# A change to a kernel

A Trainium2 kernel in raw Bass. Each change is traced through the code before it is run; then its result is given, and at the end why.

## The reference

~~~python
import numpy as np
import jax
import jax.numpy as jnp
def _softmax(x, axis=-1):
    return jax.nn.softmax(x, axis=axis)
def _gelu(x):
    return jax.nn.gelu(x, approximate=True)
def _silu(x):
    return jax.nn.silu(x)
def _sigmoid(x):
    return jax.nn.sigmoid(x)
def _layernorm(x, axis=-1, eps=1e-05):
    m = jnp.mean(x, axis=axis, keepdims=True)
    v = jnp.var(x, axis=axis, keepdims=True)
    return (x - m) / jnp.sqrt(v + eps)
def _scatter_add(tgt, idx, src, axis=0):
    return tgt.at[idx].add(src)
def _segment_sum(src, seg, n):
    return jax.ops.segment_sum(src, seg, n)
kernel_name = 'mk_adj_preln_d1_adj_r2_1dba7e'
def setup_inputs(seed: int=0):
    np.random.seed(seed)
    _w = jnp.asarray
    def _rec_inputs():
        import jax
        import jax.numpy as jnp
        _gk = jax.random.key(seed)
        x = -0.0002928 + 1 * jax.random.normal(jax.random.fold_in(_gk, 1), (4096, 256), jnp.float32)
        _a = jax.random.bernoulli(jax.random.fold_in(_gk, 2), 0.000488281, (4096, 4096))
        _a = jnp.logical_or(_a, jnp.swapaxes(_a, -1, -2))
        _a = jnp.logical_or(_a, jnp.eye(4096, dtype=bool))
        _af = _a.astype(jnp.float32)
        _af = _af * jax.random.uniform(jax.random.fold_in(_gk, 3), (4096, 4096), jnp.float32, 0.05, 1)
        adj = _af
        return (x, adj)
    x, adj = _rec_inputs()
    def _L0_gnn_setup():
        import jax, jax.numpy as jnp
        import numpy as np
        N = 4096
        DIN = 256
        DOUT = 256
        key = jax.random.key(seed)
        k1, k2, k3 = jax.random.split(key, 3)
        x = jax.random.normal(k1, (N, DIN), dtype=jnp.float32)
        adj = jax.random.uniform(k2, (N, N), dtype=jnp.float32)
        W = jax.random.normal(k3, (DIN, DOUT), dtype=jnp.float32) * (1.0 / np.sqrt(DIN))
        b = jnp.zeros((DOUT,), dtype=jnp.float32)
        return {'x': x, 'adj': adj, 'W': W, 'b': b}
    _L0_gnn_all = _L0_gnn_setup()
    _L0_gnn_in = {k: v for k, v in _L0_gnn_all.items() if k in ('W', 'b')}
    del _L0_gnn_all
    return {'x': x, 'adj': adj, 'L0_gnn_W': _L0_gnn_in['W'], 'L0_gnn_b': _L0_gnn_in['b']}
def reference(x, adj, L0_gnn_W, L0_gnn_b):
    import jax
    import jax.numpy as jnp
    def _L0_gnn_ref(x, adj, W, b):
        import jax, jax.numpy as jnp
        import numpy as np
        N = 4096
        DIN = 256
        DOUT = 256
        rowsum = adj.sum(axis=1)
        d_inv_sqrt = jnp.where(rowsum > 0, rowsum ** (-0.5), 0.0)
        normalized_adj = d_inv_sqrt[:, None] * adj * d_inv_sqrt[None, :]
        support = normalized_adj @ x
        out = support @ W + b
        return jax.nn.relu(out)
    h = jnp.maximum(_layernorm(x, axis=-1), 0.0)
    x = x + _L0_gnn_ref(h, adj, L0_gnn_W, L0_gnn_b)
    return x
_drawn_inputs = setup_inputs
def setup_inputs(seed=0):
    import zlib
    import numpy as np
    out = dict(_drawn_inputs(seed))
    spreads = {'L0_gnn_b': (0.0, 0.1)}
    factors = {}
    for name, (base, spread) in spreads.items():
        noise = np.random.default_rng([zlib.crc32(name.encode()), seed]).standard_normal(out[name].shape)
        drawn = base * np.exp(spread * noise) if base else spread * noise
        out[name] = jnp.asarray(drawn.astype(out[name].dtype))
    for name, factor in factors.items():
        out[name] = (out[name] * factor).astype(out[name].dtype)
    return out
~~~

## The kernel

This version passes the check below.

~~~python
from contextlib import ExitStack
import numpy as np
import concourse.bass as bass
from concourse import mybir
ALU = mybir.AluOpType
ACT = mybir.ActivationFunctionType
F32 = mybir.dt.float32
F32R = mybir.dt.float32r
P = 128
DMA = 16
EPS = 1e-5
TINY = float(np.finfo(np.float32).tiny)
PW = 512
BW = PW // P
SLOT = 4
WIDTHS = [2, 2, 2, 2, 2, 2, 4, 4, 4, 4, 4]
NP = 8
NB = 32
STEPS = len(WIDTHS)
LAST = STEPS - 1
FIRST = [sum(WIDTHS[:k]) for k in range(STEPS)]
NARROW = [w == 2 for w in WIDTHS]
RAW = 3
AHEAD = 5
HELD = 2
def chunk_of(k):
    c = k - 1
    return c if AHEAD <= c < NP else None
def panel_order(k):
    return list(range(HELD, NP)) + list(range(HELD)) if k == LAST else list(range(NP))
def slot_table():
    table = []
    for k, width in enumerate(WIDTHS):
        n = SLOT // width
        order = panel_order(k)
        for q in range(NP // n):
            table.append((k, q, order[q * n:(q + 1) * n]))
    return table
SLOTS = slot_table()
BASE = [next(g for g, slot in enumerate(SLOTS) if slot[0] == k) for k in range(STEPS)]
def nat_table():
    spread = {(2, 4): (2, 2, 0, 0), (2, 8): (2, 3, 3, 0), (4, 8): (1, 2, 1, 1, 1, 1, 1, 0)}
    table, m = [], 2 * WIDTHS[0]
    for k in range(LAST):
        for count in spread[WIDTHS[k], 2 * WIDTHS[k + 1]]:
            table.append(range(m, m + count))
            m += count
    return table + [range(0)] * (len(SLOTS) - len(table))
NATS = nat_table()
def scale_slots():
    table = {}
    for g, (k, q, _) in enumerate(SLOTS):
        for m in NATS[g]:
            if m % 2 and m // 2 >= RAW * BW:
                last = BASE[k + 1] - 1
                table.setdefault(min(g + 2, last), []).append(m // 2)
    return table
MADE = scale_slots()
def slot_done(g):
    k, q, panels = SLOTS[g]
    return NP * k + (q + 1) * len(panels) if g >= 0 else 0
def pieces(g):
    return sum(2 if NARROW[k] else 1 for k, _, _ in SLOTS[:g + 1]) if g >= 0 else 0
def at_least(eng, sem, value):
    if value > 0:
        eng.wait_ge(sem, value)
def build(nc, x, x_t, adj, adj_t, w, b, out):
    N, D = adj.shape[0], w.shape[0]
    FD = D // P
    HALF = N // 2
    LN = 3
    LA = 4
    RING = 3
    ROT = 2
    LX = 3
    adj_rows = adj.rearrange("(j p) (c k) -> j c p k", p=P, k=HALF)
    with ExitStack() as ctx:
        def sb(name, shape, dt=F32):
            return ctx.enter_context(nc.sbuf_tensor(name, shape, dt))
        def ps(name, shape):
            return ctx.enter_context(nc.psum_tensor(name, shape, F32))
        def sem(name):
            return ctx.enter_context(nc.semaphore(name))
        w_sb = sb("w_sb", [P, FD, D])
        b_sb = sb("b_sb", [P, FD])
        ident = sb("ident", [P, P])
        minus_half = sb("minus_half", [P, BW])
        stats = sb("stats", [P, NB, 6])
        mean2 = sb("mean2", [P, BW])
        mean_dif = sb("mean_dif", [P, BW])
        mean_dif2 = sb("mean_dif2", [P, BW])
        m2 = sb("m2", [P, BW])
        m2_eps = sb("m2_eps", [P, BW])
        var = sb("var", [P, BW])
        minus_mean = sb("minus_mean", [P, NB])
        rstd = sb("rstd", [P, NB])
        part = sb("part", [P, NB, 2])
        row_sum = sb("row_sum", [P, NB])
        row_safe = sb("row_safe", [P, NB])
        row_pos = sb("row_pos", [P, NB])
        row_pow = sb("row_pow", [P, NB])
        d = sb("d", [P, NB])
        s = sb("s", [P, NB])
        G = sb("G", [P, NB, 2, D], F32R)
        acc = sb("acc", [P, NP - HELD, FD, PW])
        nat = [sb(f"nat{e}", [P, HALF]) for e in range(LN)]
        at = [sb(f"at{e}", [P, SLOT, PW]) for e in range(LA)]
        hi = [sb(f"hi{e}", [P, SLOT, PW], F32R) for e in range(RING)]
        lo = [sb(f"lo{e}", [P, SLOT, PW], F32R) for e in range(RING)]
        turned = [sb(f"turned{e}", [P, BW * D]) for e in range(2)]
        def hT(c):
            return turned[c % 2][:, :].rearrange("p (f r) -> p f r", r=PW)
        def hW(c):
            return turned[c % 2][:, :].rearrange("p (t f) -> p t f", f=D)
        def h(c):
            if c == AHEAD - 1:
                flat = acc[:, NP - HELD - 1, :, :].rearrange("p f r -> p (f r)")
            elif c < AHEAD:
                e = c % 2
                flat = at[2 + c // 2][:, 2 * e:2 * e + 2, :].rearrange("p a k -> p (a k)")
            else:
                flat = turned[c % 2][:, :]
            return flat.rearrange("p (t f) -> p t f", f=D)
        def d_row(pos):
            r = pos // 2
            start = (r % 2) * 2 * PW + (pos % 2) * PW
            return nat[r // 2][:, start:start + PW]
        def d_rows(r):
            return nat[r // 2][:, (r % 2) * 2 * PW:(r % 2 + 1) * 2 * PW].rearrange("p (a k) -> p a k", k=PW)
        def d_wide(pos, t):
            start = (pos % 2) * PW + t * P
            return turned[0][:, start:start + P]
        def x_out(pos):
            e = pos % LX
            flat = nat[2][:, e * BW * D:(e + 1) * BW * D] if e < 2 else turned[1][:, :]
            return flat.rearrange("p (f r) -> p f r", r=PW)
        def total(pos):
            return acc[:, pos % (NP - HELD), :, :]
        held = [ps(f"held{e}", [P, FD, PW]) for e in range(HELD)]
        moved = [ps(f"moved{e}", [P, FD, PW]) for e in range(ROT)]
        x_landed = [sem(f"x_landed{e}") for e in range(AHEAD)]
        w_landed = sem("w_landed")
        b_landed = sem("b_landed")
        nat_landed = [sem(f"nat_landed{e}") for e in range(LN)]
        at_landed = [sem(f"at_landed{e}") for e in range(LA)]
        x_out_landed = [sem(f"x_out_landed{e}") for e in range(LX)]
        consts_made = sem("consts_made")
        stats_made = sem("stats_made")
        mean_ready = sem("mean_ready")
        rstd_ready = sem("rstd_ready")
        h_ready = sem("h_ready")
        h_turned = sem("h_turned")
        hT_ready = sem("hT_ready")
        hW_done = sem("hW_done")
        hW_ready = sem("hW_ready")
        raw_hi_made = sem("raw_hi_made")
        raw_ready = sem("raw_ready")
        nat_summed = sem("nat_summed")
        s_ready = sem("s_ready")
        G_hi_made = sem("G_hi_made")
        G_ready = sem("G_ready")
        hi_ready = sem("hi_ready")
        lo_ready = sem("lo_ready")
        panel_done = sem("panel_done")
        half_done = sem("half_done")
        taken = sem("taken")
        d_wide_ready = sem("d_wide_ready")
        d_turned = sem("d_turned")
        d_row_ready = sem("d_row_ready")
        scaled = sem("scaled")
        rectified = sem("rectified")
        out_ready = sem("out_ready")
        stored = [sem(f"stored{e}") for e in range(LX)]
        pool_step = sem("pool_step")
        uses = {}
        over = [None] * ROT
        def use(key, pair, signal, count):
            uses[key] = (pair, over[pair])
            over[pair] = (signal, count)
        for c in range(AHEAD):
            use(("turn", c), c % ROT, hT_ready, c + 1)
        gathered = 0
        for k in range(STEPS):
            for pos, i in enumerate(panel_order(k)):
                if i >= HELD:
                    use(("panel", k, i), gathered % ROT, taken, gathered + 1)
                    gathered += 1
                c = chunk_of(k)
                if c is not None and pos == 5:
                    use(("turn", c), gathered % ROT, hT_ready, c + 1)
                if c is not None and pos == 6:
                    use(("project", c), gathered % ROT, hW_ready, c - RAW + 1)
                if k == LAST and pos % 2 == 0:
                    use(("d_row", pos // 2), gathered % ROT, d_row_ready, pos // 2 + 1)
        def pair_of(key):
            return moved[uses[key][0]]
        def chunk_product(c):
            return held[c % 2] if c < AHEAD else pair_of(("project", c))
        def G_count(j):
            return j - RAW * BW + 1
        block = ctx.enter_context(nc.Block())
        @block.sync
        def _(sp):
            def load_x(c):
                if c >= AHEAD:
                    sp.wait_ge(G_ready, G_count(BW * (c - 1) - 1))
                sp.dma_start(h(c), x[c]).then_inc(x_landed[c % AHEAD], DMA)
            def load_nat(m):
                at_least(sp, nat_summed, m - LN + 1)
                sp.dma_start(nat[m % LN][:, :], adj_rows[m // 2, m % 2]).then_inc(nat_landed[m % LN], DMA)
            def load_slot(g):
                if g in (2, 3):
                    sp.wait_ge(h_turned, 2 * (g - 1))
                at_least(sp, lo_ready, pieces(g - LA))
                sp.dma_start(at[g % LA][:, :, :], adj_t[g]).then_inc(at_landed[g % LA], DMA)
            load_x(0)
            load_x(1)
            sp.dma_start(w_sb[:, :, :], w.rearrange("(f p) n -> p f n", p=P)).then_inc(w_landed, DMA)
            load_x(2)
            load_x(3)
            for m in range(2 * WIDTHS[0]):
                load_nat(m)
                if m == 1:
                    load_x(4)
            load_slot(0)
            load_slot(1)
            sp.dma_start(b_sb[:, :], b).then_inc(b_landed, DMA)
            order = panel_order(LAST)
            for g, (k, q, _) in enumerate(SLOTS):
                if k == LAST and q == 1:
                    sp.wait_ge(nat_summed, 2 * NB)
                    sp.wait_ge(G_ready, G_count(NB - 1))
                    for pos in range(LX):
                        sp.dma_start(x_out(pos), x_t[order[pos]]).then_inc(x_out_landed[pos], DMA)
                if q == 2 and chunk_of(k) is not None:
                    load_x(chunk_of(k))
                if not NARROW[k]:
                    if g + 2 < len(SLOTS):
                        load_slot(g + 2)
                for m in NATS[g]:
                    load_nat(m)
                if NARROW[k]:
                    load_slot(g + 2)
            for pos in range(NP - 1):
                sp.wait_ge(out_ready, pos + 1)
                sp.dma_start(out[order[pos]], x_out(pos)).then_inc(stored[pos % LX], DMA)
                if pos + LX < NP:
                    sp.wait_ge(stored[pos % LX], DMA * (pos // LX + 1))
                    sp.dma_start(x_out(pos), x_t[order[pos + LX]]).then_inc(x_out_landed[pos % LX], DMA)
            for f in range(FD):
                sp.wait_ge(out_ready, NP + f)
                sp.dma_start(out[order[NP - 1], :, f, :],
                             x_out(NP - 1)[:, f, :]).then_inc(stored[(NP - 1) % LX], DMA)
            for e in range(LX):
                pieces_stored = len(range(e, NP, LX)) + (FD - 1 if e == (NP - 1) % LX else 0)
                sp.wait_ge(stored[e], DMA * pieces_stored)
        @block.scalar
        def _(act):
            def sum_nat(m):
                act.wait_ge(nat_landed[m % LN], DMA * (m // LN + 1))
                nc.scalar.activation(nat[m % LN][:, :], nat[m % LN][:, :], ACT.Copy,
                                     accum_out=part[:, m // 2, m % 2:m % 2 + 1]).then_inc(nat_summed, 1)
            def round_slot(g):
                k = SLOTS[g][0]
                act.wait_ge(at_landed[g % LA], DMA * (g // LA + 1))
                at_least(act, panel_done, slot_done(g - RING))
                if not NARROW[k]:
                    nc.scalar.copy(hi[g % RING][:, :, :], at[g % LA][:, :, :]).then_inc(hi_ready, 1)
                    return
                for c in range(2):
                    j = FIRST[k] + c
                    act.wait_ge(s_ready, j + 1)
                    nc.scalar.activation(hi[g % RING][:, 2 * c:2 * c + 2, :], at[g % LA][:, 2 * c:2 * c + 2, :],
                                         ACT.Copy, scale=s[:, j:j + 1]).then_inc(hi_ready, 1)
            def take_turned(c):
                act.wait_ge(h_turned, c + 1)
                if 2 <= c < AHEAD:
                    act.wait_ge(hW_done, c - 1)
                nc.scalar.copy(hT(c), pair_of(("turn", c))[:, :, :]).then_inc(hT_ready, 1)
            def round_raw(c):
                act.wait_ge(hW_done, c + 1)
                nc.scalar.copy(G[:, BW * c:BW * (c + 1), 0, :],
                               held[c % 2][:, :, :].rearrange("p a (t f) -> p (a t) f", f=D)).then_inc(raw_hi_made, 1)
            def take_product(c):
                act.wait_ge(hW_done, c + 1)
                nc.scalar.copy(hW(c), chunk_product(c)[:, :, :].rearrange("p a (t f) -> p (a t) f", f=D)
                               ).then_inc(hW_ready, 1)
            def take_d_rows(r):
                act.wait_ge(d_turned, r + 1)
                act.wait_ge(nat_summed, 2 * NB)
                nc.scalar.copy(d_rows(r), pair_of(("d_row", r))[:, :, :]).then_inc(d_row_ready, 1)
            def rectify(pos, f):
                act.wait_ge(scaled, FD * pos + f + 1)
                nc.scalar.activation(total(pos)[:, f, :], total(pos)[:, f, :], ACT.Relu,
                                     bias=b_sb[:, f:f + 1]).then_inc(rectified, 1)
            take_turned(0)
            take_turned(1)
            sum_nat(0)
            round_raw(0)
            sum_nat(1)
            take_turned(2)
            sum_nat(2)
            round_raw(1)
            take_turned(3)
            sum_nat(3)
            round_raw(2)
            take_turned(4)
            round_slot(0)
            take_product(3)
            round_slot(1)
            take_product(4)
            for g, (k, q, _) in enumerate(SLOTS):
                c = chunk_of(k)
                if NARROW[k]:
                    for m in NATS[g]:
                        sum_nat(m)
                if g + 2 < len(SLOTS):
                    round_slot(g + 2)
                if c is not None and q == 5:
                    take_turned(c)
                if not NARROW[k]:
                    for m in NATS[g]:
                        sum_nat(m)
                if c is not None and q == 6:
                    take_product(c)
                if k == LAST:
                    if q == 0:
                        act.wait_ge(b_landed, DMA)
                    else:
                        for f in range(FD):
                            rectify(q - 1, f)
                    if q % 2 == 0:
                        take_d_rows(q // 2)
            for f in range(FD):
                rectify(NP - 1, f)
        @block.gpsimd
        def _(pool):
            step = [0]
            def then(ins):
                step[0] += 1
                ins.then_inc(pool_step, 1)
                pool.wait_ge(pool_step, step[0])
            then(nc.gpsimd.memset(minus_half[:, :], -0.5))
            then(nc.gpsimd.memset(ident[:, :], 0.0))
            nc.gpsimd.affine_select(out=ident[:, :], in_=ident[:, :], compare_op=ALU.not_equal, fill=1.0,
                                    base=0, pattern=[[-1, P]], channel_multiplier=1).then_inc(consts_made, 1)
            def mean_of(c):
                tiles = slice(c * BW, (c + 1) * BW)
                pool.wait_ge(stats_made, BW * (c + 1))
                then(nc.gpsimd.tensor_tensor(out=mean2[:, :], in0=stats[:, tiles, 1], in1=stats[:, tiles, 4],
                                             op=ALU.add))
                nc.gpsimd.tensor_scalar(minus_mean[:, tiles], mean2[:, :], -0.5, None,
                                        ALU.mult).then_inc(mean_ready, 1)
                pool.wait_ge(mean_ready, c + 1)
            def rstd_of(c):
                tiles = slice(c * BW, (c + 1) * BW)
                then(nc.gpsimd.tensor_tensor(out=mean_dif[:, :], in0=stats[:, tiles, 1], in1=stats[:, tiles, 4],
                                             op=ALU.subtract))
                then(nc.gpsimd.tensor_tensor(out=m2[:, :], in0=stats[:, tiles, 2], in1=stats[:, tiles, 5],
                                             op=ALU.add))
                then(nc.gpsimd.tensor_tensor(out=mean_dif2[:, :], in0=mean_dif[:, :], in1=mean_dif[:, :],
                                             op=ALU.mult))
                then(nc.gpsimd.tensor_scalar(m2_eps[:, :], m2[:, :], 1.0 / D, EPS, ALU.mult, ALU.add))
                then(nc.gpsimd.tensor_scalar(mean_dif2[:, :], mean_dif2[:, :], 0.25, None, ALU.mult))
                then(nc.gpsimd.tensor_tensor(out=var[:, :], in0=mean_dif2[:, :], in1=m2_eps[:, :], op=ALU.add))
                nc.gpsimd.tensor_tensor(out=rstd[:, tiles], in0=var[:, :], in1=minus_half[:, :],
                                        op=ALU.pow).then_inc(rstd_ready, 1)
            def scale_of(j):
                one = slice(j, j + 1)
                pool.wait_ge(nat_summed, 2 * (j + 1))
                then(nc.gpsimd.tensor_tensor(out=row_sum[:, one], in0=part[:, j, 0:1], in1=part[:, j, 1:2],
                                             op=ALU.add))
                nc.gpsimd.tensor_scalar(row_pos[:, one], row_sum[:, one], 0.0, None, ALU.is_gt)
                then(nc.gpsimd.tensor_scalar(row_safe[:, one], row_sum[:, one], TINY, None, ALU.max))
                then(nc.gpsimd.tensor_tensor(out=row_pow[:, one], in0=row_safe[:, one], in1=minus_half[:, 0:1],
                                             op=ALU.pow))
                then(nc.gpsimd.tensor_tensor(out=d[:, one], in0=row_pow[:, one], in1=row_pos[:, one], op=ALU.mult))
                pool.wait_ge(rstd_ready, j // BW + 1)
                nc.gpsimd.tensor_tensor(out=s[:, one], in0=d[:, one], in1=rstd[:, one],
                                        op=ALU.mult).then_inc(s_ready, 1)
            def widen(pos):
                i = panel_order(LAST)[pos]
                pool.wait_ge(G_ready, G_count(NB - BW - 1))
                at_least(pool, d_turned, pos // 2)
                for t in range(BW):
                    j = BW * i + t
                    wide = nc.gpsimd.tensor_scalar(d_wide(pos, t), ident[:, :], 0.0, d[:, j:j + 1], ALU.mult,
                                                   ALU.add)
                    if t < BW - 1:
                        then(wide)
                    else:
                        wide.then_inc(d_wide_ready, 1)
            mean_of(0)
            mean_of(1)
            rstd_of(0)
            mean_of(2)
            mean_of(3)
            mean_of(4)
            scale_of(0)
            rstd_of(1)
            scale_of(1)
            for k in range(LAST):
                first = FIRST[k + 1]
                for t in range(WIDTHS[k + 1]):
                    if t == 2 and chunk_of(k) is not None:
                        mean_of(chunk_of(k))
                        rstd_of(chunk_of(k))
                    scale_of(first + t)
                if 2 <= k + 2 < AHEAD:
                    rstd_of(k + 2)
            for pos in range(NP):
                widen(pos)
        @block.vector
        def _(dve):
            def take_stats(c):
                dve.wait_ge(x_landed[c % AHEAD], DMA * (c // AHEAD + 1))
                for t in range(BW):
                    nc.vector.bn_stats(stats[:, c * BW + t, :], h(c)[:, t, :]).then_inc(stats_made, 1)
            def centre(c):
                dve.wait_ge(mean_ready, c + 1)
                for t in range(BW):
                    j = BW * c + t
                    nc.vector.tensor_scalar(h(c)[:, t, :], h(c)[:, t, :], minus_mean[:, j:j + 1], 0.0,
                                            ALU.add, ALU.max).then_inc(h_ready, 1)
            def rest_of_raw(c):
                dve.wait_ge(raw_hi_made, c + 1)
                tiles = slice(BW * c, BW * (c + 1))
                nc.vector.tensor_tensor(out=G[:, tiles, 1, :],
                                        in0=held[c % 2][:, :, :].rearrange("p a (t f) -> p (a t) f", f=D),
                                        in1=G[:, tiles, 0, :].bitcast(F32), op=ALU.subtract).then_inc(raw_ready, 1)
            def make_G(j):
                c = j // BW
                own = hW(c)[:, j % BW, :]
                dve.wait_ge(hW_ready, c - RAW + 1)
                dve.wait_ge(s_ready, j + 1)
                nc.vector.tensor_scalar(G[:, j, 0, :], own, s[:, j:j + 1], None, ALU.mult).then_inc(G_hi_made, 1)
                dve.wait_ge(G_hi_made, G_count(j))
                nc.vector.scalar_tensor_tensor(out=G[:, j, 1, :], in0=own, scalar=s[:, j:j + 1],
                                               in1=G[:, j, 0, :].bitcast(F32), op0=ALU.mult,
                                               op1=ALU.subtract).then_inc(G_ready, 1)
            def subtract(g, c=0):
                k = SLOTS[g][0]
                dve.wait_ge(hi_ready, pieces(g - 1) + c + 1)
                at_least(dve, panel_done, slot_done(g - RING))
                if NARROW[k]:
                    j = FIRST[k] + c
                    tiles = slice(2 * c, 2 * c + 2)
                    nc.vector.scalar_tensor_tensor(out=lo[g % RING][:, tiles, :], in0=at[g % LA][:, tiles, :],
                                                   scalar=s[:, j:j + 1], in1=hi[g % RING][:, tiles, :].bitcast(F32),
                                                   op0=ALU.mult, op1=ALU.subtract).then_inc(lo_ready, 1)
                else:
                    nc.vector.tensor_tensor(out=lo[g % RING][:, :, :], in0=at[g % LA][:, :, :],
                                            in1=hi[g % RING][:, :, :].bitcast(F32),
                                            op=ALU.subtract).then_inc(lo_ready, 1)
            def gather(k, pos):
                i = panel_order(k)[pos]
                if i < HELD:
                    return
                dve.wait_ge(panel_done, NP * k + pos + 1)
                own = acc[:, i - HELD, :, :]
                pair = pair_of(("panel", k, i))
                if k == 0:
                    nc.vector.tensor_copy(own, pair[:, :, :]).then_inc(taken, 1)
                else:
                    dve.wait_ge(taken, (NP - HELD) * (k - 1) + i - HELD + 1)
                    nc.vector.tensor_tensor(out=own, in0=pair[:, :, :], in1=own, op=ALU.add).then_inc(taken, 1)
            def scale_rows(pos):
                i = panel_order(LAST)[pos]
                dve.wait_ge(d_row_ready, pos // 2 + 1)
                if i < HELD:
                    dve.wait_ge(out_ready, pos - (NP - HELD) + 1)
                    if pos < NP - 1:
                        dve.wait_ge(panel_done, NP * LAST + pos + 1)
                else:
                    dve.wait_ge(taken, (NP - HELD) * LAST + i - HELD + 1)
                for f in range(FD):
                    if pos == NP - 1:
                        dve.wait_ge(half_done, f + 1)
                    whole = held[i][:, f, :] if i < HELD else total(pos)[:, f, :]
                    nc.vector.tensor_tensor(out=total(pos)[:, f, :], in0=whole, in1=d_row(pos),
                                            op=ALU.mult).then_inc(scaled, 1)
            def add_x(pos):
                dve.wait_ge(rectified, FD * (pos + 1))
                dve.wait_ge(x_out_landed[pos % LX], DMA * (pos // LX + 1))
                nc.vector.tensor_tensor(out=x_out(pos), in0=total(pos), in1=x_out(pos),
                                        op=ALU.add).then_inc(out_ready, 1)
            def add_last_x(f):
                pos = NP - 1
                dve.wait_ge(rectified, FD * pos + f + 1)
                dve.wait_ge(x_out_landed[pos % LX], DMA * (pos // LX + 1))
                nc.vector.tensor_tensor(out=x_out(pos)[:, f, :], in0=total(pos)[:, f, :], in1=x_out(pos)[:, f, :],
                                        op=ALU.add).then_inc(out_ready, 1)
            take_stats(0)
            take_stats(1)
            centre(0)
            centre(1)
            take_stats(2)
            take_stats(3)
            centre(2)
            centre(3)
            take_stats(4)
            rest_of_raw(0)
            centre(4)
            rest_of_raw(1)
            rest_of_raw(2)
            for g in range(2):
                for c in range(2):
                    subtract(g, c)
            for g, (k, q, panels) in enumerate(SLOTS):
                c = chunk_of(k)
                if NARROW[k] and NARROW[SLOTS[g + 2][0]]:
                    for p in range(2):
                        gather(k, 2 * q + p)
                        subtract(g + 2, p)
                elif NARROW[k]:
                    for p in range(2):
                        gather(k, 2 * q + p)
                    subtract(g + 2)
                elif g + 2 < len(SLOTS):
                    subtract(g + 2)
                if c is not None and q == 3:
                    take_stats(c)
                if c is not None and q == 4:
                    centre(c)
                for j in MADE.get(g, ()):
                    make_G(j)
                if k == LAST and q >= 1:
                    add_x(q - 1)
                if not NARROW[k]:
                    gather(k, q)
                if k == LAST:
                    scale_rows(q)
            for f in range(FD):
                add_last_x(f)
        @block.tensor
        def _(pe):
            def pair_free(key):
                if uses[key][1] is not None:
                    signal, count = uses[key][1]
                    pe.wait_ge(signal, count)
            def turn(c):
                key = ("turn", c)
                pair_free(key)
                pe.wait_ge(h_ready, BW * (c + 1))
                for f in range(FD):
                    for t in range(BW):
                        mm = nc.tensor.transpose(pair_of(key)[:, f, t * P:(t + 1) * P],
                                                 h(c)[:, t, f * P:(f + 1) * P], ident[:, :])
                mm.then_inc(h_turned, 1)
            def project(c):
                half = BW // 2
                if c >= AHEAD:
                    pair_free(("project", c))
                elif c >= 2:
                    pe.wait_ge(raw_ready, c - 1)
                pe.wait_ge(hT_ready, c + 1)
                for a in range(2):
                    for t in range(half):
                        tile = half * a + t
                        for f in range(FD):
                            mm = nc.tensor.matmul(chunk_product(c)[:, a, t * D:(t + 1) * D],
                                                  hT(c)[:, f, tile * P:(tile + 1) * P], w_sb[:, f, :],
                                                  start=(f == 0), stop=(f == FD - 1))
                mm.then_inc(hW_done, 1)
            def multiply(k, pos, i, g, p):
                if i < HELD:
                    into = held[i]
                    if k == 0:
                        pe.wait_ge(hW_ready, 2 - i)
                else:
                    into = pair_of(("panel", k, i))
                    pair_free(("panel", k, i))
                n = len(SLOTS[g][2])
                outer = [(c, f) for f in range(FD) for c in range(WIDTHS[k])] if (k, pos) == (LAST, NP - 1) else \
                    [(c, f) for c in range(WIDTHS[k]) for f in range(FD)]
                for c, f in outer:
                    j = FIRST[k] + c
                    t = c * n + p
                    if f == 0 and (c == 0 or NARROW[k]):
                        pe.wait_ge(hi_ready, pieces(g - 1) + c + 1)
                        pe.wait_ge(lo_ready, pieces(g - 1) + c + 1)
                    if f == 0 and pos == 0:
                        if j < RAW * BW:
                            pe.wait_ge(raw_ready, j // BW + 1)
                        else:
                            pe.wait_ge(G_ready, G_count(j))
                    begins = c == 0 and (i >= HELD or k == 0)
                    ends = c == WIDTHS[k] - 1 and (i >= HELD or k == LAST)
                    big, small = (G[:, j, a, f * P:(f + 1) * P] for a in range(2))
                    nc.tensor.matmul(into[:, f, :], big, hi[g % RING][:, t, :], start=begins, stop=False)
                    nc.tensor.matmul(into[:, f, :], big, lo[g % RING][:, t, :], start=False, stop=False)
                    mm = nc.tensor.matmul(into[:, f, :], small, hi[g % RING][:, t, :], start=False, stop=ends)
                    if (k, pos) == (LAST, NP - 1) and c == WIDTHS[k] - 1:
                        mm.then_inc(half_done, 1)
                    if c == WIDTHS[k] // 2 - 1 and f == FD - 1:
                        amid(k, pos)
                if (k, pos) != (LAST, NP - 1):
                    mm.then_inc(panel_done, 1)
            def turn_d(r):
                key = ("d_row", r)
                pair_free(key)
                for a in range(2):
                    pe.wait_ge(d_wide_ready, 2 * r + a + 1)
                    for t in range(BW):
                        mm = nc.tensor.transpose(pair_of(key)[:, a, t * P:(t + 1) * P], d[:, 4*panel_order(LAST)[2*r+a]+t:4*panel_order(LAST)[2*r+a]+t+1].to_broadcast([P, P]),
                                                 ident[:, :])
                mm.then_inc(d_turned, 1)
            def amid(k, pos):
                if chunk_of(k) is not None and pos == 5:
                    turn(chunk_of(k))
                if chunk_of(k) is not None and pos == 6:
                    project(chunk_of(k))
                if k == LAST and pos % 2 == 0:
                    turn_d(pos // 2)
            pe.wait_ge(consts_made, 1)
            turn(0)
            turn(1)
            pe.wait_ge(w_landed, DMA)
            project(0)
            turn(2)
            project(1)
            turn(3)
            project(2)
            turn(4)
            project(3)
            project(4)
            for g, (k, q, panels) in enumerate(SLOTS):
                for p, i in enumerate(panels):
                    pos = q * len(panels) + p
                    multiply(k, pos, i, g, p)
def kernel(**inputs):
    import concourse.bacc as bacc
    from concourse.bass_utils import run_bass_kernel_spmd
    x, adj, w, b = (np.asarray(inputs[name]) for name in ("x", "adj", "L0_gnn_W", "L0_gnn_b"))
    n, dim = x.shape
    blocks = adj.reshape(NP, PW, NB, P)
    slots = [blocks[panels, :, FIRST[k]:FIRST[k] + WIDTHS[k], :].transpose(3, 2, 0, 1).reshape(P, SLOT, PW)
             for k, _, panels in SLOTS]
    arrays = {
        "in_x": np.ascontiguousarray(x.reshape(NP, BW, P, dim).transpose(0, 2, 1, 3)),
        "in_x_t": np.ascontiguousarray(x.reshape(NP, PW, dim // P, P).transpose(0, 3, 2, 1)),
        "in_adj": np.ascontiguousarray(adj),
        "in_adj_t": np.ascontiguousarray(np.stack(slots)),
        "in_w": np.ascontiguousarray(w),
        "in_b": np.ascontiguousarray(b.reshape(dim // P, P).T),
    }
    nc = bacc.Bacc("TRN2", target_bir_lowering=False, num_devices=1)
    args = [nc.dram_tensor(name, a.shape, mybir.dt.from_np(a.dtype), kind="ExternalInput").ap()
            for name, a in arrays.items()]
    out = nc.dram_tensor("out", arrays["in_x_t"].shape, F32, kind="ExternalOutput").ap()
    build(nc, *args, out)
    r = run_bass_kernel_spmd(nc, [arrays], core_ids=[0])
    return np.ascontiguousarray(np.asarray(r.results[0]["out"]).transpose(0, 3, 2, 1)).reshape(n, dim)
~~~

## The check

Each version is built for the chip and then run in the instruction-level simulator with its race detector on. The run must end, and the outputs must be finite and agree with the reference within bounds. A version can fail by a data race, a semaphore race, a deadlock, NaN or inf, wrong values, a read of memory that it has not written, or a refusal by the build. The simulator fills memory that was never written with NaN and refuses most reads of bytes that still belong to an earlier tile.

## Change 1, to the kernel above

~~~diff
--- before.py
+++ after.py
@@ -13,21 +13,24 @@
 PW = 512
 BW = PW // P
 SLOT = 4
-WIDTHS = [2, 2, 2, 2, 2, 2, 4, 4, 4, 4, 4]
+WIDTHS = [2] * 14 + [4]
 NP = 8
 NB = 32
 STEPS = len(WIDTHS)
 LAST = STEPS - 1
 FIRST = [sum(WIDTHS[:k]) for k in range(STEPS)]
 NARROW = [w == 2 for w in WIDTHS]
-RAW = 3
+RAW = 7
 AHEAD = 5
+TURNED_IN = {5: 5, 6: 7, 7: 10}
+LOADING = {k - 4 if c < 7 else k - 3: c for c, k in TURNED_IN.items()}
+MEASURING = {k - 2: c for c, k in TURNED_IN.items()}
+CENTRING = {k - 1: c for c, k in TURNED_IN.items()}
+TURNING = {k: c for c, k in TURNED_IN.items()}
+PROJECTING = {k + 1: c for c, k in TURNED_IN.items()}
 HELD = 2
-def chunk_of(k):
-    c = k - 1
-    return c if AHEAD <= c < NP else None
 def panel_order(k):
-    return list(range(HELD, NP)) + list(range(HELD)) if k == LAST else list(range(NP))
+    return [0] + list(range(HELD, NP)) + [1] if k == LAST else list(range(NP))
 def slot_table():
     table = []
     for k, width in enumerate(WIDTHS):
@@ -39,20 +42,19 @@
 SLOTS = slot_table()
 BASE = [next(g for g, slot in enumerate(SLOTS) if slot[0] == k) for k in range(STEPS)]
 def nat_table():
-    spread = {(2, 4): (2, 2, 0, 0), (2, 8): (2, 3, 3, 0), (4, 8): (1, 2, 1, 1, 1, 1, 1, 0)}
     table, m = [], 2 * WIDTHS[0]
-    for k in range(LAST):
-        for count in spread[WIDTHS[k], 2 * WIDTHS[k + 1]]:
-            table.append(range(m, m + count))
-            m += count
-    return table + [range(0)] * (len(SLOTS) - len(table))
+    for g in range(len(SLOTS)):
+        end = min(2 * WIDTHS[0] + max(g + 3, 2 * (g + 1) if g < 2 else 0) + g // 13, 2 * NB)
+        table.append(range(m, max(m, end)))
+        m = max(m, end)
+    return table
 NATS = nat_table()
 def scale_slots():
     table = {}
     for g, (k, q, _) in enumerate(SLOTS):
         for m in NATS[g]:
             if m % 2 and m // 2 >= RAW * BW:
-                last = BASE[k + 1] - 1
+                last = BASE[LAST] - 1
                 table.setdefault(min(g + 2, last), []).append(m // 2)
     return table
 MADE = scale_slots()
@@ -127,15 +129,14 @@
             return nat[r // 2][:, start:start + PW]
         def d_rows(r):
             return nat[r // 2][:, (r % 2) * 2 * PW:(r % 2 + 1) * 2 * PW].rearrange("p (a k) -> p a k", k=PW)
-        def d_wide(pos, t):
-            start = (pos % 2) * PW + t * P
-            return turned[0][:, start:start + P]
         def x_out(pos):
             e = pos % LX
             flat = nat[2][:, e * BW * D:(e + 1) * BW * D] if e < 2 else turned[1][:, :]
             return flat.rearrange("p (f r) -> p f r", r=PW)
         def total(pos):
-            return acc[:, pos % (NP - HELD), :, :]
+            if pos == 0:
+                return turned[0][:, :].rearrange("p (f r) -> p f r", r=PW)
+            return acc[:, (pos - 1) % (NP - HELD), :, :]
         held = [ps(f"held{e}", [P, FD, PW]) for e in range(HELD)]
         moved = [ps(f"moved{e}", [P, FD, PW]) for e in range(ROT)]
         x_landed = [sem(f"x_landed{e}") for e in range(AHEAD)]
@@ -164,7 +165,6 @@
         panel_done = sem("panel_done")
         half_done = sem("half_done")
         taken = sem("taken")
-        d_wide_ready = sem("d_wide_ready")
         d_turned = sem("d_turned")
         d_row_ready = sem("d_row_ready")
         scaled = sem("scaled")
@@ -185,13 +185,15 @@
                 if i >= HELD:
                     use(("panel", k, i), gathered % ROT, taken, gathered + 1)
                     gathered += 1
-                c = chunk_of(k)
-                if c is not None and pos == 5:
-                    use(("turn", c), gathered % ROT, hT_ready, c + 1)
-                if c is not None and pos == 6:
-                    use(("project", c), gathered % ROT, hW_ready, c - RAW + 1)
-                if k == LAST and pos % 2 == 0:
-                    use(("d_row", pos // 2), gathered % ROT, d_row_ready, pos // 2 + 1)
+                if pos == 0 and k in TURNING:
+                    use(("turn", TURNING[k]), gathered % ROT, hT_ready, TURNING[k] + 1)
+                if pos == 0 and k in PROJECTING:
+                    c = PROJECTING[k]
+                    signal, count = (raw_ready, c + 1) if c < RAW else (hW_ready, c - RAW + 1)
+                    use(("project", c), gathered % ROT, signal, count)
+                if pos == 0 and k == LAST:
+                    for q in range(NP // 2):
+                        use(("d_row", q), (gathered + q) % ROT, d_row_ready, q + 1)
         def pair_of(key):
             return moved[uses[key][0]]
         def chunk_product(c):
@@ -203,7 +205,7 @@
         def _(sp):
             def load_x(c):
                 if c >= AHEAD:
-                    sp.wait_ge(G_ready, G_count(BW * (c - 1) - 1))
+                    sp.wait_ge(hW_done, c - 1)
                 sp.dma_start(h(c), x[c]).then_inc(x_landed[c % AHEAD], DMA)
             def load_nat(m):
                 at_least(sp, nat_summed, m - LN + 1)
@@ -232,14 +234,11 @@
                     sp.wait_ge(G_ready, G_count(NB - 1))
                     for pos in range(LX):
                         sp.dma_start(x_out(pos), x_t[order[pos]]).then_inc(x_out_landed[pos], DMA)
-                if q == 2 and chunk_of(k) is not None:
-                    load_x(chunk_of(k))
-                if not NARROW[k]:
-                    if g + 2 < len(SLOTS):
-                        load_slot(g + 2)
+                if q == 0 and k in LOADING:
+                    load_x(LOADING[k])
                 for m in NATS[g]:
                     load_nat(m)
-                if NARROW[k]:
+                if g + 2 < len(SLOTS):
                     load_slot(g + 2)
             for pos in range(NP - 1):
                 sp.wait_ge(out_ready, pos + 1)
@@ -280,7 +279,8 @@
             def round_raw(c):
                 act.wait_ge(hW_done, c + 1)
                 nc.scalar.copy(G[:, BW * c:BW * (c + 1), 0, :],
-                               held[c % 2][:, :, :].rearrange("p a (t f) -> p (a t) f", f=D)).then_inc(raw_hi_made, 1)
+                               chunk_product(c)[:, :, :].rearrange("p a (t f) -> p (a t) f", f=D)
+                               ).then_inc(raw_hi_made, 1)
             def take_product(c):
                 act.wait_ge(hW_done, c + 1)
                 nc.scalar.copy(hW(c), chunk_product(c)[:, :, :].rearrange("p a (t f) -> p (a t) f", f=D)
@@ -306,31 +306,29 @@
             round_raw(2)
             take_turned(4)
             round_slot(0)
-            take_product(3)
+            round_raw(3)
             round_slot(1)
-            take_product(4)
+            round_raw(4)
             for g, (k, q, _) in enumerate(SLOTS):
-                c = chunk_of(k)
-                if NARROW[k]:
-                    for m in NATS[g]:
-                        sum_nat(m)
+                for m in NATS[g]:
+                    sum_nat(m)
                 if g + 2 < len(SLOTS):
                     round_slot(g + 2)
-                if c is not None and q == 5:
-                    take_turned(c)
-                if not NARROW[k]:
-                    for m in NATS[g]:
-                        sum_nat(m)
-                if c is not None and q == 6:
-                    take_product(c)
+                if q == 0 and k in TURNING:
+                    take_turned(TURNING[k])
+                if q == 0 and k in PROJECTING:
+                    if PROJECTING[k] < RAW:
+                        round_raw(PROJECTING[k])
+                    else:
+                        take_product(PROJECTING[k])
                 if k == LAST:
                     if q == 0:
                         act.wait_ge(b_landed, DMA)
+                        for r in range(NP // 2):
+                            take_d_rows(r)
                     else:
                         for f in range(FD):
                             rectify(q - 1, f)
-                    if q % 2 == 0:
-                        take_d_rows(q // 2)
             for f in range(FD):
                 rectify(NP - 1, f)
         @block.gpsimd
@@ -378,18 +376,7 @@
                 pool.wait_ge(rstd_ready, j // BW + 1)
                 nc.gpsimd.tensor_tensor(out=s[:, one], in0=d[:, one], in1=rstd[:, one],
                                         op=ALU.mult).then_inc(s_ready, 1)
-            def widen(pos):
-                i = panel_order(LAST)[pos]
-                pool.wait_ge(G_ready, G_count(NB - BW - 1))
-                at_least(pool, d_turned, pos // 2)
-                for t in range(BW):
-                    j = BW * i + t
-                    wide = nc.gpsimd.tensor_scalar(d_wide(pos, t), ident[:, :], 0.0, d[:, j:j + 1], ALU.mult,
-                                                   ALU.add)
-                    if t < BW - 1:
-                        then(wide)
-                    else:
-                        wide.then_inc(d_wide_ready, 1)
+            measured = set()
             mean_of(0)
             mean_of(1)
             rstd_of(0)
@@ -399,17 +386,16 @@
             scale_of(0)
             rstd_of(1)
             scale_of(1)
-            for k in range(LAST):
-                first = FIRST[k + 1]
-                for t in range(WIDTHS[k + 1]):
-                    if t == 2 and chunk_of(k) is not None:
-                        mean_of(chunk_of(k))
-                        rstd_of(chunk_of(k))
-                    scale_of(first + t)
-                if 2 <= k + 2 < AHEAD:
-                    rstd_of(k + 2)
-            for pos in range(NP):
-                widen(pos)
+            for j in range(WIDTHS[0], NB):
+                g = next(g for g in range(len(SLOTS)) if 2 * j + 1 in NATS[g])
+                k, q, _ = SLOTS[g]
+                if q == 1 and k in MEASURING and g not in measured:
+                    measured.add(g)
+                    mean_of(MEASURING[k])
+                    rstd_of(MEASURING[k])
+                scale_of(j)
+                if j in (3, 5, 7):
+                    rstd_of((j + 1) // 2)
         @block.vector
         def _(dve):
             def take_stats(c):
@@ -426,7 +412,7 @@
                 dve.wait_ge(raw_hi_made, c + 1)
                 tiles = slice(BW * c, BW * (c + 1))
                 nc.vector.tensor_tensor(out=G[:, tiles, 1, :],
-                                        in0=held[c % 2][:, :, :].rearrange("p a (t f) -> p (a t) f", f=D),
+                                        in0=chunk_product(c)[:, :, :].rearrange("p a (t f) -> p (a t) f", f=D),
                                         in1=G[:, tiles, 0, :].bitcast(F32), op=ALU.subtract).then_inc(raw_ready, 1)
             def make_G(j):
                 c = j // BW
@@ -467,10 +453,10 @@
             def scale_rows(pos):
                 i = panel_order(LAST)[pos]
                 dve.wait_ge(d_row_ready, pos // 2 + 1)
-                if i < HELD:
+                if pos == NP - 1:
                     dve.wait_ge(out_ready, pos - (NP - HELD) + 1)
-                    if pos < NP - 1:
-                        dve.wait_ge(panel_done, NP * LAST + pos + 1)
+                elif i < HELD:
+                    dve.wait_ge(panel_done, NP * LAST + pos + 1)
                 else:
                     dve.wait_ge(taken, (NP - HELD) * LAST + i - HELD + 1)
                 for f in range(FD):
@@ -506,8 +492,8 @@
             for g in range(2):
                 for c in range(2):
                     subtract(g, c)
+                rest_of_raw(3 + g)
             for g, (k, q, panels) in enumerate(SLOTS):
-                c = chunk_of(k)
                 if NARROW[k] and NARROW[SLOTS[g + 2][0]]:
                     for p in range(2):
                         gather(k, 2 * q + p)
@@ -518,17 +504,18 @@
                     subtract(g + 2)
                 elif g + 2 < len(SLOTS):
                     subtract(g + 2)
-                if c is not None and q == 3:
-                    take_stats(c)
-                if c is not None and q == 4:
-                    centre(c)
+                if q == 0 and k in PROJECTING and PROJECTING[k] < RAW:
+                    rest_of_raw(PROJECTING[k])
+                if q == 0 and k in MEASURING:
+                    take_stats(MEASURING[k])
+                if q == 0 and k in CENTRING:
+                    centre(CENTRING[k])
                 for j in MADE.get(g, ()):
                     make_G(j)
-                if k == LAST and q >= 1:
-                    add_x(q - 1)
-                if not NARROW[k]:
+                if k == LAST:
+                    if q >= 1:
+                        add_x(q - 1)
                     gather(k, q)
-                if k == LAST:
                     scale_rows(q)
             for f in range(FD):
                 add_last_x(f)
@@ -541,9 +528,9 @@
             def turn(c):
                 key = ("turn", c)
                 pair_free(key)
-                pe.wait_ge(h_ready, BW * (c + 1))
-                for f in range(FD):
-                    for t in range(BW):
+                for t in range(BW):
+                    pe.wait_ge(h_ready, BW * c + t + 1)
+                    for f in range(FD):
                         mm = nc.tensor.transpose(pair_of(key)[:, f, t * P:(t + 1) * P],
                                                  h(c)[:, t, f * P:(f + 1) * P], ident[:, :])
                 mm.then_inc(h_turned, 1)
@@ -566,7 +553,7 @@
                 if i < HELD:
                     into = held[i]
                     if k == 0:
-                        pe.wait_ge(hW_ready, 2 - i)
+                        pe.wait_ge(raw_ready, AHEAD - i)
                 else:
                     into = pair_of(("panel", k, i))
                     pair_free(("panel", k, i))
@@ -592,26 +579,29 @@
                     mm = nc.tensor.matmul(into[:, f, :], small, hi[g % RING][:, t, :], start=False, stop=ends)
                     if (k, pos) == (LAST, NP - 1) and c == WIDTHS[k] - 1:
                         mm.then_inc(half_done, 1)
-                    if c == WIDTHS[k] // 2 - 1 and f == FD - 1:
-                        amid(k, pos)
+                    if pos == 0 and c < WIDTHS[k] - 1 and f == FD - 1:
+                        amid(k, c)
                 if (k, pos) != (LAST, NP - 1):
                     mm.then_inc(panel_done, 1)
             def turn_d(r):
                 key = ("d_row", r)
                 pair_free(key)
                 for a in range(2):
-                    pe.wait_ge(d_wide_ready, 2 * r + a + 1)
+                    i = panel_order(LAST)[2 * r + a]
                     for t in range(BW):
-                        mm = nc.tensor.transpose(pair_of(key)[:, a, t * P:(t + 1) * P], d[:, 4*panel_order(LAST)[2*r+a]+t:4*panel_order(LAST)[2*r+a]+t+1].to_broadcast([P, P]),
-                                                 ident[:, :])
+                        j = BW * i + t
+                        pe.wait_ge(s_ready, j + 1)
+                        mm = nc.tensor.transpose(pair_of(key)[:, a, t * P:(t + 1) * P],
+                                                 d[:, j:j + 1].to_broadcast([P, P]), ident[:, :])
                 mm.then_inc(d_turned, 1)
-            def amid(k, pos):
-                if chunk_of(k) is not None and pos == 5:
-                    turn(chunk_of(k))
-                if chunk_of(k) is not None and pos == 6:
-                    project(chunk_of(k))
-                if k == LAST and pos % 2 == 0:
-                    turn_d(pos // 2)
+            def amid(k, c):
+                if k in TURNING:
+                    turn(TURNING[k])
+                if k in PROJECTING:
+                    project(PROJECTING[k])
+                if k == LAST and c >= 1:
+                    turn_d(2 * c - 2)
+                    turn_d(2 * c - 1)
             pe.wait_ge(consts_made, 1)
             turn(0)
             turn(1)
~~~

### Trace

1. The hunks in order.
- Constants: `WIDTHS = [2] * 14 + [4]`, so STEPS=15 and LAST=14; `RAW = 7`; LOADING={1:5, 3:6, 7:7}, MEASURING={3:5, 4:6, 8:7}, CENTRING={4:5, 5:6, 9:7}, TURNING={5:5, 6:6, 7:6→ see step 2}.
- `panel_order(LAST)` becomes [0,2..7,1].
- `nat_table` and `scale_slots` change.
- `d_wide` and its semaphore go, and `total(0)` moves to `turned[0]`.
- Use table, `load_x` wait, sp order, `round_raw` through `chunk_product`, act order, pool order, dve order, per-tile `turn`, `multiply`'s `raw_ready` wait, `turn_d` and `amid` change.

2. The dictionaries. TURNED_IN={5:5, 6:7, 7:10}. LOADING: c=5 gives 1, c=6 gives 7-4=3, c=7 gives 10-3=7. MEASURING={3:5, 5:6, 8:7}, CENTRING={4:5, 6:6, 9:7}, TURNING={5:5, 7:6, 10:7}, PROJECTING={6:5, 8:6, 11:7}. This corrects the values in step 1.

3. Slots. Each narrow step has n=2, so q runs 0..3 and there are 56 narrow slots. The last step has n=1 and q=0..7, slots 56..63. In total 64 slots, the same shape per slot. Width sum is 28+4=32=NB. FIRST[14]=28.

4. NATS. m starts at 4. g=0: end=4+max(3,2)=7, so 4,5,6. g=1: 4+max(4,4)=8, so 7. g=2: 9; g=12: 4+15=19; g=13: 4+16+1=21. g=51: 4+54+3=61; g=52: 4+55+4=63; g=53: min(64,64)=64. All 64 are loaded by g=53, before LAST.
Tile j needs nat 2j+1. Step k needs j=2k and 2k+1, that is m up to 4k+3, and act rounds slot BASE[k]=4k at iteration g=4k-2, after the sums of g. End at g=4k-2 must be at least 4k+4: 4+4k+1+g//13≥4k+5. For k=1, g=2: end 9 ≥ 8. In range.

5. The last step is wide: G for j=28..31 carries s, and `hi` carries plain copies. For narrow steps j<28 the slot is scaled by s, and G is raw for j<RAW*BW=28. These agree, and make_G covers 28..31.
MADE: m=57,59,61,63. The end is 59 at g=50 (4+53+3=60, so m≤59). g=49: 4+52+3=59, m=58. g=48: 58, m=57. Hence m=57 at g=48 gives make at 50; m=59 at g=50 gives 52; g=52 end 63 gives m=61,62, made at 54; g=53 m=63, made at min(55,55)=55. One each, in order.

6. Does `hW` for c=7 exist when make_G(28) runs? Projection 7 is in k=11 (slots 44..47), and take_product(7) comes at act g=44. `dve.wait_ge(hW_ready, 1)`: c-RAW+1=1. hW(7)=turned[1]. hT(7)=turned[1] was read by project(7), finished by hW_done≥8. Fine.

7. The initial phase. Chunks 3 and 4 go into held[1], held[0]. `project(3)` waits raw_ready≥2 (rest_of_raw(1) of held[1]); `project(4)` waits raw_ready≥3 (held[0] chunk 2). project(2) waits raw_ready≥1. Act: round_slot(0), round_raw(3), round_slot(1), round_raw(4). DVE: subtract(0,0),(0,1), rest_of_raw(3), subtract(1,·), rest_of_raw(4). Does round_slot(0) close a cycle? It waits at_landed[0], s_ready 1 and 2. s needs nat 0..3; sum_nat(3) precedes. Round_slot(1) uses the same s. No cycle there. SP: load_slot(2) needs h_turned≥2 and load_slot(3) ≥4; x chunks 0,1 live in at[2] and 2,3 in at[3], and chunk 4 in acc. Reads of at[2] by the stats and centre precede the turn.
Multiply k=0: held[0] waits raw_ready≥5 and held[1] waits raw_ready≥4, met by ordered DVE increments. Held[0] last read is rest_of_raw(4)=5. Closed. Act's own read comes before by raw_hi_made.

8. acc panel 5 holds h(4) until turn(4). The gather at k=0 writing acc[5] waits panel_done≥8, after turn(4) in PE order.

9. Pair rotation. Turns 0..4 use pairs 0,1,0,1,0. Then panel (0,2) uses gathered=0, pair 0, over=hT_ready 5; (0,3) pair 1, hT_ready 4. At k=5, pos 0 is i=0, gathered=30, even, so turn uses pair 0. It must be issued before panel (5,2), which also uses pair 0 with over=(hT_ready,6). `amid(5,0)` runs within pos 0 at c=0: condition `c < WIDTHS-1`, c=0 only. pair_free(turn 5) waits taken≥29 (last user of pair 0 is gathered index 28, count 29). That is gather of (4,6). DVE does that in slot g=19. Fine.
Project(5) at k=6: gathered=36, pair 0, signal (raw_ready, 6). raw_ready≥6 follows DVE's read, which follows act's. Project(6) at k=8: raw_ready 7. Project(7) at k=11: hW_ready 1. Last: gathered=84, d_row q uses pairs 0,1,0,1, and d_row 0 overwrites taken≥83, d_row 1 taken≥84. Then panels (14,2): pair 0, over d_row_ready≥3; (14,3): pair 1, d_row_ready≥4. Amid calls: k==LAST and c=1 gives turn_d(0), turn_d(1); c=2 gives 2,3. Good; c=0 none.

10. The project start flags. In a pair bank, tiles t=0,1 each D=256 columns; start per group closes before the next begins, so each finishes. Clearing bits leaves data. The held accumulators sit open in other banks, held[0], while amid writes the moved banks; separate banks.

11. Act vs DVE deadlock around turning k=5 (g=20). PE multiply(5,0) c=0 needs hi, lo of slot 20 first piece, then turn(5) needs h_ready 24: centre(5) at DVE g=16 (k=4,q=0). c=1 of pos 0 waits on nothing from act g=20. Act at g=20 runs sums, round_slot(22), then take_turned(5). round_slot(22) waits panel_done≥slot_done(19): k=4,q=3: 32+8=40, all before. OK. DVE at g=20: gather(5,0) is i=0, returns; subtract(22,0), gather(5,1) returns, subtract(22,1). Fine.
k=6, g=24: project(5) waits taken and hT_ready≥6. Act round_raw(5) waits hW_done 6, after round_slot(26) needing slot_done(23)=48, all of k=5. DVE rest_of_raw(5) comes at g=24 after subtract(26) pieces, which wait panel_done 48. Then PE panel (6,2) waits raw_ready≥6. No cycle. Is G chunk 5 (j=20..23) ready for k=10? Yes, and chunk 6 (24..27) ready at k=8 for k=12. `pe.wait_ge(raw_ready, j//BW+1)`: 6, 7. Good.

12. `take_turned(c)`, c=5: writes turned[1]. Loading h(5) into turned[1] waits hW_done≥4: project(3) read hT(3)=turned[1]. c=6: turned[0], hW_done≥5, project(4) done. c=7: turned[1], hW_done≥6, project(5) at k=6, SP loads at k=7 (g=28). SP waits without blocking earlier work; its earlier slots 29 and before are queued. project(5) needs slot 24. Fine. take_turned(7) overwrites h(7) in turned[1] after h_turned 8; DVE centre earlier via h_ready. Take_turned(5) overwrites h(5) itself after h_turned≥6: good.
x_landed[c%5] for c=5 waits 32; separate buffers, and chunk 0 was consumed long ago.

13. Pool order. mean_of(5) when g in k=3, q==1 holds an odd m. g=13: end 21, previous end 19, so m=19,20; 2j+1=19 gives j=9. mean_of(5) runs. k=5, q=1: g=21: end 4+24+1=29, previous 28, so m=28: even! That range is `range(28, 29)`, since g=20 ends at 4+23+1=28. It holds no number of the form 2j+1. The test `if q == 1 and k in MEASURING` is reached only for a g containing an odd m: j=13 (m=27) has g=20, q=0, and j=14 (m=29) has g=22, q=2. So can chunk 6 be measured elsewhere? `mean_of` is called for 0..4 and here only, so mean_of(6) and rstd_of(6) are never emitted.

14. Check of chunk 7: k=8, q=1 is g=33. End at 32 is 4+35+2=41, at 33 is 42, so m=41, j=20, and mean_of(7) is emitted. Only chunk 6 falls out.

15. Consequence. `centre(6)` runs on DVE at k=6, q=0 (g=24): `dve.wait_ge(mean_ready, c + 1)` with 7. mean_ready stands at 6 after chunks 0..5. Could mean_of(7) supply the seventh? It first does `pool.wait_ge(stats_made, BW * (c + 1))` = 32, and DVE issues take_stats(7) at g=32, after centre(6). take_stats(6) at g=20 leaves stats_made at 28. Pool waits for DVE and DVE waits for pool: a cycle with no other incrementer of either semaphore. SP, act and PE then stall on lo_ready and panel_done.

16. Is anything met earlier, before g=24? Pool order for chunks 2..4: j=3,5,7 emit rstd 2,3,4, before j=8, 12, 16 need them. mean_of(5) at j=9 needs take_stats(5) at DVE g=12, whose subtracts reach slot 14, that is j=6,7, already scaled. Nat loads at g=0 wait nat_summed up to 4, supplied by sum_nat(3). Per-tile turn waits BW*c+t+1 match the per-tile h_ready increments on the strict-FIFO Vector queue.

17. The end phase, briefly. total(0) in turned[0]: its last prior reader is project(6), at k=8, long before. In `turn_d`, `pe.wait_ge(s_ready, j + 1)` follows the pool's d write, which was itself waited on. Operands are SBUF into PSUM, as the Trainium skill's PSUM page requires of TensorE. None of this is reached.

18. Weighing. No build refusal or earlier race appears in the printed lines. The missing mean_of(6) is certain on every schedule, since it comes from the static tables. The forecast is a hang with DVE at centre(6) waiting mean_ready≥7 and pool in mean_of(7) waiting stats_made≥32.

Verdict before the run: it deadlocks (chance of passing: 3 in 100).

### Result

The version deadlocked.

~~~text
DeadlockException: Deadlock detected!
simulate(): machine quiescent with 14 timeline(s) still parked — deadlock:
  Core 0: PE waits for DVE, DVE waits for PL, PL waits for ACT, ACT waits for PE.
  Core 0: PE is stuck at I-3259 (EventSemaphore, just before kernel.py:577): taken (Sem136) is 36 and must be >= 37. DVE I-1782 (TensorTensor, kernel.py:452) would add 1, but comes 5 instructions after I-1776, where DVE is stuck; 53 more instructions would add to it.
  Core 0: DVE is stuck at I-1776 (TensorScalarPtr, kernel.py:409): mean_ready (Sem119) is 6 and must be >= 7. PL
~~~

## Trying a fix

Steps 13 to 15 of the trace found this: `mean_of(6)` is never emitted. DVE at I-1776 is `centre(6)`, with `mean_ready` 6 against 7; PE's `taken` 36 against 37 follows. PL's line is cut; the message has it behind ACT, likely on `nat_summed`.

~~~diff
--- before.py
+++ after.py
@@ -390,6 +390,6 @@
                 g = next(g for g in range(len(SLOTS)) if 2 * j + 1 in NATS[g])
                 k, q, _ = SLOTS[g]
-                if q == 1 and k in MEASURING and g not in measured:
-                    measured.add(g)
+                if q >= 1 and k in MEASURING and k not in measured:
+                    measured.add(k)
                     mean_of(MEASURING[k])
                     rstd_of(MEASURING[k])
~~~

Chunk 6 is now measured before `scale_of(14)`, at g=22; chunks 5 and 7 keep j=9 and j=20, and `k not in measured` emits each once. `take_stats(6)` at DVE g=20 needs only scales 10 and 11, and s for j=14 is first needed at ACT g=26, so no cycle appears. `centre(6)` gets its seventh count. The risk is a fault in the later steps, never reached by the failed run; their recounted pair, slot and end-phase waits close. Chance of passing: 88 in 100.

The patched version passed the check.

The run confirms that chunk 6 was the only missing measurement and that no later step fails this check; it was not run on a chip. The patch cures the fault: `mean_of(6)` and `rstd_of(6)` are now emitted at j=14. The only waits it adds are those inside `mean_of(6)` and `rstd_of(6)`, and it gives up no part of the change. The try's "likely on `nat_summed`" was a guess at left-out lines; the code's counts agree with it. No other printed place needs mending.

## Why change 1 failed

The rule that decides comes from the code: a wait needs an increment that is emitted and reachable. Before the change, `t == 2 and chunk_of(k) is not None` tied each measurement to a scale index inside a width-4 step, so it fired once per late chunk, whatever `NATS` held.

A chip would hang too, as the Trainium skill's page on hangs lists unsatisfiable semaphore waits; not run.

The trace in hindsight. Steps 13 and 14 decided it, with the stalled wait of `centre(6)` in step 15.
Step 1: "MEASURING={3:5, 4:6, 8:7}" and "CENTRING={4:5, 5:6, 9:7}" are false; the values are 5:6 and 6:6, as step 2 has them. Its TURNING entry "6:6" is false too, and chunk 7 is missing there: TURNING={5:5, 7:6, 10:7}.
Step 5: "The end is 59 at g=50" is false; the end is 60, and 59 is the last nat loaded there.
Step 15: "SP, act and PE then stall on lo_ready and panel_done" is false for PE, which waits taken≥37. Its "Pool waits for DVE" is false here: Pool waits for ACT. By the code, panel_done stops at 52 and ACT's round_slot(29) needs 54.
Step 18: "pool in mean_of(7) waiting stats_made≥32" is false; Pool stops earlier, in scale_of(18), which needs nat_summed≥38 while 36 are summed. These positions are derived from the code.

To carry over. When a one-time stage is emitted from a condition on a computed schedule table, enumerate the table and confirm that the condition fires exactly once for every chunk whose completion another engine awaits.
